# A change to a kernel

A Trainium2 kernel in raw Bass. Each change is traced through the code before it is run; then its result is given, and at the end why.

## The inputs

From the reference program:

~~~python
kernel_name = 'mk_seq_preln_d1_jaxref_r4_537309'
_drawn_inputs = setup_inputs
def setup_inputs(seed: int=0):
    np.random.seed(seed)
    _w = jnp.asarray
    def _L0_attn_setup():
        import jax, jax.numpy as jnp
        import numpy as np
        B, T, E, H = (2, 512, 256, 16)
        D = E // H
        key = jax.random.key(seed)
        k = jax.random.split(key, 6)
        return {'x': jax.random.normal(k[0], (B, T, E), dtype=jnp.float32), 'w_att_val': jax.random.normal(k[1], (H, D, D), dtype=jnp.float32) * (6.0 / D) ** 0.5, 'wv_w': jax.random.normal(k[2], (E, E), dtype=jnp.float32) * E ** (-0.5), 'wv_b': jnp.zeros((E,), dtype=jnp.float32), 'out_w': jax.random.normal(k[3], (E, E), dtype=jnp.float32) * E ** (-0.5), 'out_b': jnp.zeros((E,), dtype=jnp.float32)}
    _L0_attn_in = _L0_attn_setup()
    def _L0_ffn_setup():
        import jax, jax.numpy as jnp
        import numpy as np
        BLOCK = 16
        _GRID = jnp.array([0.0, 0.5, 1.0, 1.5, 2.0, 3.0, 4.0, 6.0], dtype=jnp.float32)
        _MID = jnp.array([0.25, 0.75, 1.25, 1.75, 2.5, 3.5, 5.0], dtype=jnp.float32)
        def fp4_quant_dequant(x):
            shape = x.shape
            xb = x.reshape(shape[:-1] + (shape[-1] // BLOCK, BLOCK))
            scale = jnp.max(jnp.abs(xb), axis=-1, keepdims=True) / 6.0
            scale = jnp.maximum(scale, jnp.float32(1e-12))
            xn = xb / scale
            idx = jnp.searchsorted(_MID, jnp.abs(xn))
            q = _GRID[idx] * jnp.sign(xn) * scale
            return q.reshape(shape)
        def fp4_linear(x, w):
            xq = fp4_quant_dequant(x)
            wq = fp4_quant_dequant(w)
            return jnp.einsum('bsk,nk->bsn', xq, wq)
        key = jax.random.key(seed)
        k1, k2, k3, k4 = jax.random.split(key, 4)
        H, I = (256, 704)
        x = jax.random.normal(k1, (4, 1024, H), dtype=jnp.float32)
        w_gate = jax.random.normal(k2, (I, H), dtype=jnp.float32) * 0.02
        w_up = jax.random.normal(k3, (I, H), dtype=jnp.float32) * 0.02
        w_down = jax.random.normal(k4, (H, I), dtype=jnp.float32) * 0.02
        return {'x': x, 'w_gate': w_gate, 'w_up': w_up, 'w_down': w_down}
    _L0_ffn_in = _L0_ffn_setup()
    _d = {'L0_attn_x': _L0_attn_in['x'], 'L0_attn_w_att_val': _L0_attn_in['w_att_val'], 'L0_attn_wv_w': _L0_attn_in['wv_w'], 'L0_attn_wv_b': _L0_attn_in['wv_b'], 'L0_attn_out_w': _L0_attn_in['out_w'], 'L0_attn_out_b': _L0_attn_in['out_b'], 'L0_ffn_w_gate': _L0_ffn_in['w_gate'], 'L0_ffn_w_up': _L0_ffn_in['w_up'], 'L0_ffn_w_down': _L0_ffn_in['w_down']}
    _x0 = _d['L0_attn_x']
    _d['L0_attn_x'] = jax.random.normal(jax.random.fold_in(jax.random.key(seed), 1), (16, 512, 256), dtype=_x0.dtype)
    del _x0
    return _d
def setup_inputs(seed=0):
    import zlib
    import numpy as np
    out = dict(_drawn_inputs(seed))
    spreads = {'L0_attn_wv_b': (0.0, 0.1), 'L0_attn_out_b': (0.0, 0.1)}
    factors = {}
    for name, (base, spread) in spreads.items():
        noise = np.random.default_rng([zlib.crc32(name.encode()), seed]).standard_normal(out[name].shape)
        drawn = base * np.exp(spread * noise) if base else spread * noise
        out[name] = jnp.asarray(drawn.astype(out[name].dtype))
    for name, factor in factors.items():
        out[name] = (out[name] * factor).astype(out[name].dtype)
    return out
~~~

## The kernel

This version passes the check below. Parts that the changes do not touch are left out, as marked.

~~~python
import concourse.bass as bass
from concourse import mybir
from contextlib import ExitStack
F32 = mybir.dt.float32
F32R = mybir.dt.float32r
ALU = mybir.AluOpType
ACT = mybir.ActivationFunctionType
AX = mybir.AxisListType
P = 128
B, T, E = 16, 512, 256
H, D = 16, 16
I = 704
TT = T // P
TILES = B * TT
HALVES = E // P
HH = H // HALVES
QUAD = 4
QUADS = H // QUAD
# ... lines 19 to 21 left out
VW = 32
KM = 4 * D
# ... lines 24 to 30 left out
def spread(ap, n):
    return ap.unsqueeze(2).broadcast_to([ap.shape[0], ap.shape[1], n])
def blocks(ap):
    return ap.rearrange("p (k n) -> p k n", n=BLK)
def normalized(dve, xn_row, x_row, mean, rstd):
    return dve.tensor_scalar(xn_row.rearrange("p (a d h) -> p a d h", d=D, h=HH),
                             x_row.rearrange("p o (a h d) -> p (o a) d h", d=D, h=HH),
                             mean, rstd, ALU.subtract, ALU.mult)
def wait(eng, semaphore, count):
    if not (isinstance(count, int) and count <= 0):
        eng.wait_ge(semaphore, count)
def rounds(eng, body, first, loop, last, unroll=2):
    for n in range(first, unroll * loop[0]):
# ... lines 44 to 49 left out
def build(nc, x, w_att, wv_w, wv_b, out_w, out_b, w_gate, w_up, w_down, out):
    def dram(name, shape, dt):
        return nc.dram_tensor(name, shape, dt, kind="Internal").ap()
    x_rows = dram("x_rows", [B, HALVES, 4, D, HH, T], F32)
    q_rows = dram("q_rows", [B, HALVES, 2, D, HH, T], F32)
    max_rows = dram("max_rows", [B * QUADS, 2 * QUAD * TT, TT, 32], F32)
# ... lines 56 to 58 left out
    with whole:
        def sb(name, shape, dt=F32, ctx=whole):
            return ctx.enter_context(nc.sbuf_tensor(name, shape, dt))
# ... lines 62 to 64 left out
        splits = sb("splits", [P, 4, HALVES, T], F32R)
# ... lines 66 to 73 left out
        sems = {n: whole.enter_context(nc.semaphore(n)) for n in
# ... lines 75 to 99 left out
def first_block(nc, ctx, x, w_att, wv_w, wv_b, out_w, out_b, w_gate, w_up, w_down,
                xn, splits, v_dense, stats, mean_var, rstd, minus_half, eps, ident, x_all, out_T, out_bias,
                x_rows, q_rows, gate_up_kept, down_kept, sems, qw_high, qw_low, vw_high, vw_low, v_bias):
    def sb(name, shape, dt=F32):
        return ctx.enter_context(nc.sbuf_tensor(name, shape, dt))
    def pb(name, shape):
        return ctx.enter_context(nc.psum_tensor(name, shape, F32))
    def sem(name):
        return ctx.enter_context(nc.semaphore(name))
# ... lines 109 to 126 left out
    turn_bank = [pb(f"turn_bank{k}", [P, 4, P]) for k in range(2)]
    x_bank = [pb(f"x_half{a}", [P, T]) for a in range(HALVES)]
    q_bank = [pb(f"q_half{a}", [P, T]) for a in range(HALVES)]
    v_bank = [pb(f"v_tiles{a}", [P, 2, E]) for a in range(2)]
# ... lines 131 to 135 left out
    x_first, gu_loaded, dn_loaded, vw_loaded, ow_loaded, qw_loaded, bias_loaded, kept = (
        sem(n) for n in ("x_first", "gu_loaded", "dn_loaded", "vw_loaded", "ow_loaded", "qw_loaded",
                         "bias_loaded", "kept"))
    ident_zero, ident_made, qw_zero, consts = sem("ident_zero"), sem("ident_made"), sem("qw_zero"), sem("consts")
    vw_ordered, turned, moved = sem("vw_ordered"), sem("turned"), sem("moved")
    qw_high_done, qw_split, vw_high_done, vw_split = (
        sem(n) for n in ("qw_high_done", "qw_split", "vw_high_done", "vw_split"))
    x_turned, xl_done, q_made, ql_done, v_made, v_done = (
        sem(n) for n in ("x0_turned", "x0_low_done", "q0_made", "q0_low_done", "v0_made", "v0_done"))
    dn_quantized = sem("dn_quantized")
    amax_done, scale_done, inverse_done, units_done, mag_done, shifted, unshifted, quantized = (
        sem(n) for n in ("amax_done", "scale_done", "inverse_done", "units_done", "mag_done", "shifted",
                         "unshifted", "quantized"))
    def chunk(tiles, at, width, first):
        flat = [t[:, :, :].rearrange("p r e -> p (r e)")[:, at:at + width] for t in tiles]
        k = slice((first + at) // BLK, (first + at + width) // BLK)
# ... lines 152 to 154 left out
    CHUNKS.append(chunk((dn, dn_units, dn_mag), 0, HALVES * I, NGU * E))
# ... lines 156 to 160 left out
    for c, (r, n) in enumerate(GU_CHUNKS):
        for a in range(HALVES):
            TURNS.append(([gu[:, k, a * P:(a + 1) * P] for k in range(r, r + n)],
                          gate_up_T[:, a, r * P:(r + n) * P], (quantized, c + 1)))
    for n in range(HALVES):
        TURNS.append(([dn[:, n, at:at + w] for at, w in FK[0:4]], down_T[:, 0:4, n * P:(n + 1) * P],
                      (dn_quantized, 1)))
    for k, (at, w) in enumerate(FK[4:]):
        TURNS.append(([dn[:, n, at:at + w] for n in range(HALVES)], down_T[0:w, 4 + k, :],
                      (dn_quantized, 1)))
    with nc.Block() as block:
        @block.sync
        def _(sp):
# ... lines 174 to 176 left out
            def store(a, dst, rows):
                for k, t in enumerate(rows):
# ... lines 179 to 210 left out
        def _(pool):
# ... lines 212 to 219 left out
            for n in range(HALVES):
                pool.tensor_copy(vw_dh[:, n, :].rearrange("p (a d h) -> p a d h", d=D, h=HH),
                                 vw[:, n, :].rearrange("p (a h d) -> p a d h", d=D, h=HH)).then_inc(vw_ordered, 1)
            pool.wait_ge(consts, 2)
            for d in range(2):
                pool.wait_ge(mv_done, TT * (d + 1))
                wait(pool, xn_done, TT * d)
                pool.tensor_tensor(rstd[:, :], mean_var[:, :, 1], eps[:, :], ALU.add).then_inc(rstd_base, 1)
# ... lines 228 to 233 left out
        def _(act):
            def move(n):
                src, dst, _ = TURNS[n]
                act.wait_ge(turned, n + 1)
                rows = dst.shape[0]
                bank = turn_bank[n % 2][0:rows, 0:len(src), :]
                if len(dst.shape) == 2:
                    bank = bank.rearrange("p n t -> p (n t)")
                elif dst.shape[1] != len(src):
                    bank = bank.rearrange("p (a n) t -> p a (n t)", a=dst.shape[1])
                act.activation(dst, bank, ACT.Copy).then_inc(moved, 1)
# ... lines 245 to 248 left out
            for k in range(HH):
                act.dma_start(qw[k:P:HH, :, k * D:(k + 1) * D], w_att[k:H:HH].rearrange("a d e -> d a e"))\
                   .then_inc(qw_loaded, 16)
            move(0)
            for a in range(HALVES):
                act.wait_ge(x_turned, a + 1)
                act.activation(xh[:, a, :], x_bank[a][:, :], ACT.Copy).then_inc(xh_done, 1)
            magnitude(0)
            for a in range(HALVES):
                act.wait_ge(q_made, a + 1)
                act.activation(qh[:, a, :], q_bank[a][:, :], ACT.Copy, scale=D ** -0.5).then_inc(qh_done, 1)
# ... lines 260 to 305 left out
        def _(dve):
            def statistics(d):
                wait(dve, mv_done, TT * d)
                for s in range(TT):
                    dve.bn_stats(stats[:, s, :], x_all[:, d * TT + s:d * TT + s + 1, :]).then_inc(bn_done, 1)
            def aggregate(d):
                dve.wait_ge(bn_done, TT * (d + 1))
                wait(dve, xn_done, TT * d)
# ... lines 314 to 329 left out
            def invert(c):
                dve.wait_ge(scale_done, c + 1)
                dve.reciprocal(CHUNKS[c][4], CHUNKS[c][3]).then_inc(inverse_done, 1)
# ... lines 333 to 346 left out
            def low_q(a):
                dve.wait_ge(qh_done, a + 1)
                dve.scalar_tensor_tensor(out=ql[:, a, :], in0=q_bank[a][:, :], scalar=D ** -0.5,
# ... lines 350 to 357 left out
            turned_cols = [qw[:, a, :].rearrange("p (h e) -> p e h", e=D) for a in range(HALVES)]
# ... lines 359 to 391 left out
            for a in range(2):
                dve.wait_ge(v_made, a + 1)
                dve.tensor_tensor(v_dense[:, 2 * a:2 * a + 2, :], v_bank[a][:, :, :],
                                  v_bias[:, :].unsqueeze(1).broadcast_to([P, 2, E]), ALU.add).then_inc(v_done, 1)
# ... lines 396 to 411 left out
def attention_block(nc, ctx, x, max_rows, xn, splits, v_dense, stats, mean_var, rstd, minus_half, eps, ident,
                    x_all, out_T, out_bias, x_rows, q_rows, gate_up_kept, down_kept, sems,
                    qw_high, qw_low, vw_high, vw_low, v_bias):
    def sb(name, shape, dt=F32):
        return ctx.enter_context(nc.sbuf_tensor(name, shape, dt))
    def pb(name, shape):
        return ctx.enter_context(nc.psum_tensor(name, shape, F32))
    def sem(name):
        return ctx.enter_context(nc.semaphore(name))
    q_stack = [sb(f"q_stack{g}", [P, PAIRS, T], F32R) for g in range(QUADS)]
    x_stack = [sb(f"x_stack{g}", [P, PAIRS, T], F32R) for g in range(QUADS)]
    max_stack = [sb(f"max_stack{u}", [P, PAIRS, T], F32R) for u in range(2)]
    max_ones = sb("max_ones", [P, 1, P], F32R)
    x_mid = sb("x_mid", [P, E])
    one = sb("one", [P, 1])
    raw = [sb(f"raw_{n}", [P, T]) for n in "xq"]
    xh, xl, qh, ql = (splits[:, k] for k in range(4))
# ... lines 429 to 435 stand in the diff
    max_cols = [sb(f"max_cols{u}", [P, 2 * QUAD * TT]) for u in range(2)]
# ... lines 437 to 443 stand in the diff
        sems[n] for n in ("bn_done", "mv_done", "rstd_base", "rstd_done", "xn_done", "xh_done",
                          "qh_done"))
    stored = [sems[f"stored{a}"] for a in range(HALVES)]
    x_loaded, ffn_loaded = sem("x_loaded"), sem("ffn_loaded")
    STACK = ROWS * 3 * 16
    pool_set, v_spread = sem("pool_set"), sem("v_spread")
    x_low, q_low, x_centred = sem("x_low"), sem("q_low"), sem("x_centred")
# ... lines 451 to 458 stand in the diff
    IN_STEP = {(0, 1): ("x0", "rows3"), (0, 3): ("q0", "x1", "turn0"), (1, 1): ("rows0",), (1, 3): ("v0", "turn1"),
               (2, 1): ("q1", "rows1"), (2, 3): ("proj0",), (3, 1): ("v1",), (3, 3): ("rows2", "proj1")}
    ALL = [kind for kinds in IN_STEP.values() for kind in kinds]
    PREPARE = ("x0", "q0", "x1", "q1", "v0", "v1")
    FINISH = ("rows3", "turn0", "turn1", "proj0", "proj1")
    BY_ACT = [kind for kind in ALL if kind[0] in "xq" or kind[:4] == "turn"]
    BY_DVE = [kind for kind in ALL if kind not in BY_ACT]
    TILES_IN_RING = []
# ... lines 467 to 476 stand in the diff
        return ring[AT[tile] % len(ring)]
    def stands(kind, b):
        if not isinstance(b, int):
            return True
        if b < 0 or b > B:
            return False
        return {0: kind not in FINISH, B - 1: kind not in PREPARE,
                B: kind in FINISH}.get(b, True)
    def use(kind, b, kinds=ALL):
        order = [k for k in kinds if stands(k, b)]
        if isinstance(b, int):
            before = sum(stands(k, n) for n in range(b) for k in kinds)
        else:
            before = len(kinds) * b - sum(k in FINISH for k in kinds)
        return before + order.index(kind)
    def uses_before(b, kinds):
        if isinstance(b, int):
            return sum(stands(k, n) for n in range(b) for k in kinds)
        return len(kinds) * b - sum(k in FINISH for k in kinds)
    def in_ring(tile, b):
        if tile is None:
            return False
        if isinstance(tile, str):
            return stands(tile, b)
# ... lines 501 to 516 stand in the diff
            n, c, probe = AT[tile], b, b if isinstance(b, int) else 2
            while True:
                n -= len(ring)
                if n < 0:
                    n, c, probe = n + len(TILES_IN_RING), c - 1, probe - 1
                if isinstance(b, int) and c < -1:
                    break
                if in_ring(TILES_IN_RING[n], c):
                    semaphore, count = emptied(TILES_IN_RING[n], c)
                    size = emptied(TILES_IN_RING[n], probe)[1]
                    if semaphore not in counts or size > sample[semaphore]:
                        counts[semaphore], sample[semaphore] = count, size
                    break
        return list(counts.items())
    def prepared(c):
# ... lines 532 to 541 stand in the diff
        return 2 * (place % ROWS) + place // ROWS
    def row_tile(tile, m):
        return tile[KM * m:KM * m + KM, :, :]
    with nc.Block() as block:
        @block.gpsimd
        def _(pool):
            def fill(n, at, value):
                wait(pool, pool_set, n)
                pool.memset(at, value).then_inc(pool_set, 1)
                return n + 1
            def set_up():
                n = 0
# ... lines 554 to 559 left out
                for k in range(QUADS):
                    n = fill(n, v[k][:, :, :, D:VW], 0.0)
                for k in range(QUADS):
                    n = fill(n, v[k][:, :, :, D:D + 1], 1.0)
                return n
            def deviation(d):
                pool.wait_ge(mv_done, TT * (d + 1))
                wait(pool, xn_done, TT * d)
                pool.tensor_tensor(rstd[:, :], mean_var[:, :, 1], eps[:, :], ALU.add).then_inc(rstd_base, 1)
                pool.wait_ge(rstd_base, d + 1)
                pool.tensor_tensor(rstd[:, :], rstd[:, :], minus_half[:, :], ALU.pow).then_inc(rstd_done, 1)
            def split_maxima(i, g, start):
                u, n = g % 2, QUAD * TT
                pool.wait_ge(m_used, n * (i + 1))
                if not start:
                    pool.wait_ge(m_turned, i - 1)
                pool.tensor_tensor(max_cols[u][:, 0:n].bitcast(F32R), neg_max[u][:, :],
                                   one[:, :].broadcast_to([P, n]), ALU.mult).then_inc(m_split, 1)
                pool.wait_ge(m_split, i + 1)
                pool.tensor_tensor(max_cols[u][:, n:2 * n].bitcast(F32R), neg_max[u][:, :],
                                   max_cols[u][:, 0:n], ALU.subtract).then_inc(m_low, 1)
            def ready_values(b, g, first):
                i = QUADS * b + g
                if not first:
                    pool.wait_ge(sum_used, uses_before(b, BY_DVE))
                pool.wait_ge(xn_done, TT * (b + 1))
                if not first:
                    pool.wait_ge(pv_done, 2 * (i - QUADS) + 2)
                at = x_all[:, bass.ds(i, 1), :].rearrange("p o e -> p (o e)")
# ... lines 589 to 599 stand in the diff
                    (raw[0], xh, xl, xh_done, x_low) if kind[0] == "x" else
                    (raw[1], qh, ql, qh_done, q_low))
                pool.wait_ge(kept_used, use(kind, b, BY_ACT) + 1)
                pool.wait_ge(stored[a], STORES * (b + 1))
                pool.tensor_tensor(high[:, a, :], at[:, :], one[:, :].broadcast_to([P, T]), ALU.mult).then_inc(high_done, 1)
                pool.wait_ge(high_done, HALVES * (b + 1) + a + 1)
                pool.tensor_tensor(low[:, a, :], at[:, :], high[:, a, :].bitcast(F32), ALU.subtract)\
                    .then_inc(low_done, 1)
            def normalize(d, s):
                if s == 0:
                    pool.wait_ge(rstd_done, d + 1)
                    pool.wait_ge(misc_ready, use("x1", d - 2) + 1)
                else:
                    pool.wait_ge(xn_done, TT * d + s)
                pool.tensor_tensor(x_mid[:, :], x_all[:, bass.ds(d * TT + s, 1), :].rearrange("p o e -> p (o e)"),
                                   mean_var[:, s, 0:1].broadcast_to([P, E]), ALU.subtract).then_inc(x_centred, 1)
                pool.wait_ge(x_centred, TT * (d - 2) + s + 1)
                pool.tensor_tensor(xn[:, s, :].rearrange("p (a d h) -> p a d h", d=D, h=HH),
                                   x_mid[:, :].rearrange("p (a h d) -> p a d h", d=D, h=HH),
                                   rstd[:, s:s + 1].unsqueeze(2).unsqueeze(3).broadcast_to([P, HALVES, D, HH]),
                                   ALU.mult).then_inc(xn_done, 1)
            def batch(b):
                first = isinstance(b, int) and b == 0
                last = isinstance(b, int) and b == B - 1
                for g in range(QUADS):
                    for j in range(TT):
                        for task in POOL_STEP.get((g, j), ()):
                            if task == "maxima":
                                if not (last and g == 3):
# ... lines 629 to 637 stand in the diff
                            elif task[:6] == "normal":
                                if prepared(b + 2):
                                    normalize(b + 2, int(task[6]))
                            elif prepared(b + 1):
                                split(task, b)
            pool.wait_ge(pool_set, set_up())
            split_maxima(0, 0, True)
            batch(0)
            with pool.Fori(1, B - 2) as b:
# ... lines 647 to 653 stand in the diff
                a, h0 = g * QUAD // HH, g * QUAD % HH
                sp.wait_ge(stored[a], STORES * (b + 1))
                for m in range(ROWS):
                    h = h0 + PAIRS * m
                    src = x_rows[bass.ds(b, 1), a, :, :, h:h + PAIRS, :]
                    sp.dma_start(row_tile(x_stack[g], m).bitcast(F32),
                                 src.rearrange("o k d h t -> (o k d) h t")).then_inc(stack_loaded[g], 16)
                    src = q_rows[bass.ds(b, 1), a, :, :, h:h + PAIRS, :]
                    for k in range(2):
                        sp.dma_start(row_tile(q_stack[g], m)[2 * D * k:2 * D * k + 2 * D, :, :].bitcast(F32),
                                     src.rearrange("o k d h t -> (o k d) h t")).then_inc(stack_loaded[g], 16)
            def store(c, a, dst, name, rows):
                sp.wait_ge(x_low if name[0] == "x" else q_low, HALVES * (c - 1) + a + 1)
                for k, t in enumerate(rows):
# ... lines 668 to 672 left out
            def batch(b):
                last = isinstance(b, int) and b == B - 1
                for g in range(QUADS):
                    i = QUADS * b + g
                    if not last:
                        if g % 2 == 0:
                            store_half(b + 1, g // 2)
                        sp.wait_ge(s_ready, QUAD * TT * (i + 1))
# ... lines 681 to 684 left out
            with sp.Fori(1, B - 2) as b:
                batch(b)
            batch(B - 2)
            sp.wait_ge(sum_used, use("v1", B - 2, BY_DVE) + 1)
# ... lines 689 to 692 left out
            batch(B - 1)
            sp.wait_ge(ffn_loaded, 16 * (1 + len(FK)))
        @block.tensor
        def _(pe):
            def max_scores(b, g, n):
# ... lines 698 to 702 left out
                for semaphore, count in room(tiles, b):
                    pe.wait_ge(semaphore, count)
                for m in range(ROWS):
                    pe.matmul(bank(tiles[m])[:, :], row_tile(q_stack[q], m)[:, p, s * P:(s + 1) * P],
                              row_tile(x_stack[q], m)[:, p, :], start=True, stop=True).then_inc(m_ready, 1)
            def key_scores(i, g, j, p, start):
                if not (start and j == 0):
                    pe.wait_ge(p_ready, QUAD * (TT * i + j - 1) + ROWS * p + ROWS)
                for m in range(ROWS):
                    pe.matmul(scores[ROWS * p + m][:, :], row_tile(x_stack[g], m)[:, p, j * P:(j + 1) * P],
                              row_tile(q_stack[g], m)[:, p, :], start=True, stop=False)
                for m in range(ROWS):
                    pe.matmul(scores[ROWS * p + m][:, :], row_tile(max_ones, m)[:, 0, :],
# ... lines 716 to 733 stand in the diff
                if kind[0] == "x":
                    pe.wait_ge(xn_done, TT * (c + 1))
                    for s in range(TT):
                        m = pe.transpose(out[:, s * P:(s + 1) * P], xn[:, s, a * P:(a + 1) * P], ident[:, :])
                elif kind[0] == "q":
                    pe.wait_ge(x_low, HALVES * (c - 1) + a + 1)
                    terms = [(qw_low, xl), (qw_low, xh), (qw_high, xl), (qw_high, xh)]
                    for k, (w, xs) in enumerate(terms):
                        m = pe.matmul(out[:, :], w[:, a, :], xs[:, a, :], start=(k == 0),
                                      stop=(k == len(terms) - 1))
                else:
                    pe.wait_ge(x_low, HALVES * c)
                    for half in range(2):
                        s = 2 * a + half
                        terms = [(xs, w, n) for xs, w in ((xl, vw_low), (xl, vw_high), (xh, vw_low), (xh, vw_high))
                                 for n in range(HALVES)]
                        for k, (xs, w, n) in enumerate(terms):
                            m = pe.matmul(out[:, half * E:(half + 1) * E], xs[:, n, s * P:(s + 1) * P], w[:, n, :],
                                          start=(k == 0), stop=(k == len(terms) - 1))
                m.then_inc(misc_ready, 1)
# ... lines 754 to 760 stand in the diff
                elif kind[:4] == "turn":
                    if a == 0:
                        pe.wait_ge(sum_used, uses_before(b, BY_DVE))
                    else:
                        pe.wait_ge(sum_used, use("rows3", b, BY_DVE) + 1)
                    for s in range(TT):
                        m = pe.transpose(out[:, s * P:(s + 1) * P], o_rows[:, s, a * P:(a + 1) * P],
                                         ident[:, :])
                else:
                    pe.wait_ge(kept_used, use("turn1", b, BY_ACT) + 1)
                    for half in range(2):
                        t = 2 * a + half
# ... lines 773 to 776 left out
            def other(kind, b):
                for semaphore, count in room([kind], b):
                    pe.wait_ge(semaphore, count)
# ... lines 780 to 783 left out
            def quad(b, g, first, last):
                i = QUADS * b + g
                start = first and g == 0
                ahead = not (last and g >= 2)
                for j in range(TT):
# ... lines 789 to 800 left out
                    for kind in IN_STEP.get((g, j), ()):
                        if stands(kind, b):
                            other(kind, b)
            def batch(b):
                for g in range(QUADS):
                    quad(b, g, isinstance(b, int) and b == 0, isinstance(b, int) and b == B - 1)
# ... lines 807 to 811 left out
            with pe.Fori(1, B - 2) as b:
                batch(b)
            batch(B - 2)
            batch(B - 1)
            weigh_values(B, 0, True)
            for kind in [kind for kind in ALL if kind in FINISH]:
                other(kind, B)
        @block.scalar
        def _(act):
            def exponentials(i, j, start):
                for k in range(QUAD):
                    act.wait_ge(s_ready, QUAD * (TT * i + j) + k + 1)
# ... lines 824 to 836 stand in the diff
            def keep(kind, c):
                a = int(kind[1])
                act.wait_ge(misc_ready, use(kind, c - 1) + 1)
                if kind[0] == "x":
                    wait(act, x_low, HALVES * (c - 1) + a)
                    act.activation(raw[0][:, :], bank(kind)[:, :], ACT.Copy).then_inc(kept_used, 1)
                else:
                    wait(act, q_low, HALVES * (c - 1) + a)
                    act.activation(raw[1][:, :], bank(kind)[:, :], ACT.Copy, scale=D ** -0.5).then_inc(kept_used, 1)
            def quad(b, g, first, last):
                i = QUADS * b + g
# ... lines 848 to 856 stand in the diff
                        if stands(kind, b) and kind[0] in "xq":
                            keep(kind, b + 1)
                    if j == 0 and not (last and g == 3):
                        store_maxima(i + 1, (g + 1) % QUADS)
                    if j == 1 and not (last and g == 3):
                        load_maxima(i + 1, (g + 1) % QUADS)
            def store_maxima(i, g):
                act.wait_ge(m_turned, i + 1)
                act.dma_start(max_rows[bass.ds(i, 1)].rearrange("o c r t -> (o r) c t"), max_turned[g % 2][:, :])\
                   .then_inc(max_stored, 16)
            def load_maxima(i, g):
                act.wait_ge(max_stored, 16 * (i + 1))
                if isinstance(i, int) and i < 2:
                    act.wait_ge(pool_set, ZEROED)
                rows = max_rows[bass.ds(i, 1)].rearrange("o (l h s) r t -> (o l) h (s r t)", l=2, h=QUAD)
                for m in range(ROWS):
                    act.dma_start(max_stack[g % 2][KM * m:KM * m + 2, :, :].bitcast(F32),
                                  rows[:, PAIRS * m:PAIRS * m + PAIRS, :]).then_inc(max_loaded[g], 16)
            def load_x(c):
                act.dma_start(x_all[:, bass.ds(TT * c, TT), :],
                             x[bass.ds(c, 1)].rearrange("o (s p) e -> p (o s) e", p=P)).then_inc(x_loaded, 16)
            def batch(b):
                if prepared(b + 2):
                    load_x(b + 2)
                for g in range(QUADS):
                    quad(b, g, isinstance(b, int) and b == 0, isinstance(b, int) and b == B - 1)
            store_maxima(0, 0)
            load_maxima(0, 0)
            batch(0)
            with act.Fori(1, B - 2) as b:
# ... lines 887 to 893 stand in the diff
        def _(dve):
            def reduce_max(i, g, k):
                n, m = divmod(k, ROWS)
                p, s = divmod(n, TT)
                at = TT * (PAIRS * m + p) + s
                tile = bank(("max", (g - 2) % QUADS, k))
                dve.wait_ge(m_ready, QUAD * TT * i + k + 1)
                dve.tensor_reduce(neg_max[g % 2][:, at:at + 1], tile[:, :],
                                  AX.X, ALU.max, negate=True).then_inc(m_used, 1)
            def turn_maxima(i, g, start):
                dve.wait_ge(m_low, i + 1)
                if not start:
                    dve.wait_ge(max_stored, 16 * (i - 1))
                dve.transpose(max_turned[g % 2][:, :], max_cols[g % 2][:, :]).then_inc(m_turned, 1)
            def statistics(d, tiles):
                wait(dve, mv_done, TT * d)
# ... lines 910 to 912 left out
            def aggregate_waits(d):
                dve.wait_ge(bn_done, TT * (d + 1))
                wait(dve, xn_done, TT * d)
            def aggregate():
                for s in range(TT):
                    dve.bn_aggr(mean_var[:, s, :], stats[:, s, :]).then_inc(mv_done, 1)
            def keep_values(kind, c):
                a = int(kind[1])
                dve.wait_ge(misc_ready, use(kind, c - 1) + 1)
                wait(dve, v_spread, QUADS * c)
                dve.tensor_tensor(v_dense[:, 2 * a:2 * a + 2, :], bank(kind)[:, :].rearrange("p (s e) -> p s e", e=E),
                                  v_bias[:, :].unsqueeze(1).broadcast_to([P, 2, E]), ALU.add)\
                   .then_inc(sum_used, 1)
            def weigh_rows(kind, b):
                g = int(kind[4])
                rows = bank(kind)[:, :].rearrange("p (s h c) -> p s h c", h=QUAD, c=VW)
                dve.wait_ge(misc_ready, use(kind, b) + 1)
                dve.reciprocal(recip[:, :, :], rows[:, :, :, D]).then_inc(recip_done, 1)
                dve.wait_ge(recip_done, QUADS * (b - (g == 3)) + g + 1)
                dst = o_rows[:, :, g * QUAD * D:(g + 1) * QUAD * D].rearrange("p s (h d) -> p s h d", d=D)
                dve.tensor_tensor(dst, rows[:, :, :, 0:D],
                                  recip[:, :, :].unsqueeze(3).broadcast_to([P, TT, QUAD, D]),
                                  ALU.mult).then_inc(sum_used, 1)
            def add_residual(kind, b):
                dve.wait_ge(misc_ready, use(kind, b) + 1)
                dve.wait_ge(bias_added, TT * b)
                at = x_all[:, bass.ds(TT * (b - 1) + 2 * int(kind[4]), 2), :]
                dve.tensor_tensor(at, bank(kind)[:, :].rearrange("p (s e) -> p s e", e=E), at, ALU.add)\
                   .then_inc(sum_used, 1)
            def other(kind, b):
                if kind[0] == "v":
                    keep_values(kind, b + 1)
                elif kind[:4] == "rows":
                    weigh_rows(kind, b)
                elif kind[:4] == "proj":
                    add_residual(kind, b)
            def quad(b, g, first, last):
# ... lines 950 to 953 left out
                for j in range(TT):
                    for s in range(TT):
# ... lines 956 to 959 left out
                        if j == 0 and s == 3 and turning:
                            turn_maxima(i + 1, (g + 1) % QUADS, first and g == 0)
                        if s == 2 and norm and (g, j) == AGGREGATE:
                            aggregate()
                    for kind in IN_STEP.get((g, j), ()):
# ... lines 965 to 968 left out
            def batch(b):
                for g in range(QUADS):
                    quad(b, g, isinstance(b, int) and b == 0, isinstance(b, int) and b == B - 1)
            for g in range(2):
                for k in range(QUAD * TT):
# ... lines 974 to 977 left out
            with dve.Fori(1, B - 2) as b:
                batch(b)
            batch(B - 2)
            batch(B - 1)
            for kind in ("rows3", "proj0", "proj1"):
                other(kind, B)
def ffn_block(nc, ctx, x_all, ident, minus_half, eps, gate_up_T, down_T, out):
    def sb(name, shape, dt=F32):
        return ctx.enter_context(nc.sbuf_tensor(name, shape, dt))
    def pb(name, shape):
        return ctx.enter_context(nc.psum_tensor(name, shape, F32))
    def sem(name):
        return ctx.enter_context(nc.semaphore(name))
# ... lines 991 to 1000 left out
    gu_bank = [pb(f"gu_bank{c}", [P, CH]) for c in range(4)]
    x_bank = pb("x_bank", [P, HALVES, P])
    h_bank = [pb(f"h_bank{k}", [P, 4, P]) for k in range(2)]
    y_bank = pb("y_bank", [P, E])
    f_bn, f_mv, f_base, f_rstd, f_xn = (sem(n) for n in ("f_bn", "f_mv", "f_base", "f_rstd", "f_xn"))
    x_step, x_mag_done, x_quantized = sem("x_step"), sem("x_mag_done"), sem("x_quantized")
    h_step, h_mag_done, h_quantized = sem("h_step"), sem("h_mag_done"), sem("h_quantized")
    x_turned, x_moved, gu_made, gate_done, h_made, h_turned, h_moved, y_made, y_added = (
        sem(n) for n in ("f_x_turned", "f_x_moved", "gu_made", "gate_done", "h_made", "h_turned",
                         "h_moved", "y_made", "y_added"))
    stored = sem("y_stored")
    MOVES = 3
    S = 6
# ... lines 1014 to 1016 left out
    with nc.Block() as block:
        @block.gpsimd
        def _(pool):
            def deviation(n, u):
                pool.wait_ge(f_mv, n + 1)
                wait(pool, f_xn, n - 1)
                pool.tensor_tensor(rstd[u][:, :], mean_var[u][:, 1:2], eps[:, 0:1], ALU.add)\
# ... lines 1024 to 1027 left out
            def scale_back(n, level, scale, out, step, freed, freed_by, done):
                pool.wait_ge(step, S * (n + 1))
                wait(pool, freed, freed_by)
                pool.tensor_tensor(blocks(out), blocks(level), spread(scale, BLK), ALU.mult).then_inc(done, 1)
            def body(n, u):
                if exists(n + 4):
                    deviation(n + 4, u)
# ... lines 1035 to 1042 left out
        def _(dve):
            def amax(n, src, scale, step, freed):
                wait(dve, freed, n - 1)
# ... lines 1046 to 1050 left out
            def invert(n, scale, inverse, step):
                dve.wait_ge(step, S * n + 2)
                dve.reciprocal(inverse, scale).then_inc(step, 1)
# ... lines 1054 to 1066 left out
            def body(n, u):
# ... lines 1068 to 1071 left out
                for k in range(2):
                    if k == 1 and has_x:
                        dve.wait_ge(f_rstd, m + 1)
                        wait(dve, x_step, S * (m - 1) - 2)
# ... lines 1076 to 1078 left out
                    if has_h:
                        dve.wait_ge(gu_made, 4 * n + 3 + k)
                        dve.wait_ge(gate_done, 2 * n + k + 1)
                        wait(dve, h_step, S * (n - 1) - 2)
# ... lines 1083 to 1102 left out
                if has_stats:
                    wait(dve, f_mv, n + 3)
                    dve.bn_stats(stats[u][:, :], x_all[:, bass.ds(n + 4, 1), :]).then_inc(f_bn, 1)
                if exists(n - 2):
                    dve.wait_ge(y_made, n - 1)
                    at = x_all[:, bass.ds(n - 2, 1), :].rearrange("p o e -> p (o e)")
                    dve.tensor_tensor(at, y_bank[:, :], at, ALU.add).then_inc(y_added, 1)
# ... lines 1110 to 1125 left out
        def _(act):
# ... lines 1127 to 1129 left out
            def body(n, u):
                if exists(n - 1):
                    for k in range(2):
# ... lines 1133 to 1135 left out
                        a = act.activation(h_T[1 - u][:, 4 * k:4 * k + full, :], h_bank[k][:, 0:full, :],
                                           ACT.Copy)
                        a.then_inc(h_moved, 1)
                        if full < len(slices):
                            w = slices[-1][1]
                            act.activation(h_T[1 - u][0:w, 4 * k + full, :], h_bank[k][0:w, full, :],
                                           ACT.Copy).then_inc(h_moved, 1)
                for k in range(2):
                    if exists(n + 1):
                        act.wait_ge(gu_made, 4 * (n + 1) + k + 1)
                        if k == 0:
                            wait(act, h_made, 2 * n)
# ... lines 1148 to 1152 left out
                if exists(n + 2):
                    act.wait_ge(x_turned, n + 3)
                    act.activation(x_T[u][:, :, :], x_bank[:, :, :], ACT.Copy).then_inc(x_moved, 1)
            rounds(act, body, *ROUNDS)
        @block.tensor
        def _(pe):
            def turn_x(n, u):
                pe.wait_ge(x_quantized, n + 1)
                wait(pe, x_moved, n)
# ... lines 1162 to 1164 left out
            def gate_up(n, u):
                pe.wait_ge(x_moved, n + 1)
                for c in range(4):
                    if c < 2:
                        wait(pe, gate_done, 2 * (n - 1) + c + 1)
                    else:
                        wait(pe, h_made, 2 * (n - 1) + c - 1)
# ... lines 1172 to 1175 left out
            def turn_h(n, u):
                pe.wait_ge(h_quantized, n + 1)
                for k in range(2):
                    wait(pe, h_moved, MOVES * (n - 1) + (1 if k == 0 else MOVES))
# ... lines 1180 to 1182 left out
            def down(n, u):
                wait(pe, y_added, n)
# ... lines 1185 to 1201 left out
        def _(sp):
            rows = out.rearrange("b (s p) e -> p (b s) e", p=P)
            with sp.Fori(0, TILES) as n:
                sp.wait_ge(y_added, n + 1)
                sp.dma_start(rows[:, bass.ds(n, 1), :], x_all[:, bass.ds(n, 1), :]).then_inc(stored, 16)
# ... lines 1207 to 1210 left out
def kernel(**inputs):
# ... lines 1212 to 1217 left out
    for name in _INS:
        a = _np.ascontiguousarray(inputs[name])
        arrays[f"in_{name}_dram"] = a
        args.append(nc.dram_tensor(f"in_{name}_dram", a.shape, _mybir.dt.from_np(a.dtype), kind="ExternalInput").ap())
    for i, (shape, dtype) in enumerate(_OUTS):
        dt = _mybir.dt.from_np(_np.dtype(dtype))
        args.append(nc.dram_tensor(f"out_{i}_dram", shape, dt, kind="ExternalOutput").ap())
# ... lines 1225 to 1228 left out
~~~

## The check

Each version is built for the chip and then run in the instruction-level simulator with its race detector on. The run must end, and the outputs must be finite and agree with the reference within bounds. A version can fail by a data race, a semaphore race, a deadlock, NaN or inf, wrong values, a read of memory that it has not written, or a refusal by the build. The simulator fills memory that was never written with NaN and refuses most reads of bytes that still belong to an earlier tile. The race detector takes semaphore waits and drains, with what follows from them, as order. Queue order serves between TensorE's matmuls and transposes, except in the row-tile case below; on another engine it does not order a compute instruction's write after an earlier compute instruction's read, whatever the distance. It also counts as data races, when nothing orders them, two engines on one PSUM bank and 32-partition quadrant, reads included; two matmuls from different row tiles of one tiling mode into one bank and quadrant; and two Pool instructions in which different Q7 cores both read or both write the same 16 partitions, the cores being counted from each operand's start partition. A wait on an engine's compute instruction covers its earlier compute instructions. Most reads of SBUF or PSUM bytes last written under another tensor's name are refused, padding included.

## Change 1, to the kernel above

~~~diff
--- before.py
+++ after.py
@@ -429,7 +429,6 @@
     v = [sb(f"v_quad{g}", [P, TT, QUAD, VW]) for g in range(QUADS)]
     probs = [sb(f"probs{j}", [P, QUAD, T]) for j in range(TT)]
     pv_rows = [sb(f"pv_rows{u}", [P, T]) for u in range(2)]
-    pv_more = sb("pv_more", [P, T])
     o_rows = sb("o_rows", [P, TT, E])
     o_T = [sb(f"o_T{a}", [P, T]) for a in range(HALVES)]
     neg_max = [sb(f"neg_max{u}", [P, QUAD * TT]) for u in range(2)]
@@ -437,7 +436,8 @@
     max_turned = [sb(f"max_turned{u}", [P, 2 * QUAD * TT]) for u in range(2)]
     recip = sb("recip", [P, TT, QUAD])
     scores = [pb(f"scores{k}", [P, T]) for k in range(QUAD)]
-    ring = [pb(f"ring{k}", [P, T]) for k in range(4)]
+    ring = [pb(f"ring{k}", [P, T]) for k in range(3)]
+    pv = pb("pv", [P, T])
     stack_loaded = [sem(f"stack_loaded{g}") for g in range(QUADS)]
     max_loaded = [sem(f"max_loaded{g}") for g in range(QUADS)]
     bn_done, mv_done, rstd_base, rstd_done, xn_done, xh_done, qh_done = (
@@ -451,8 +451,8 @@
     bias_added, max_stored = sem("bias_added"), sem("max_stored")
     m_ready, m_used, m_split, m_low, m_turned = (
         sem(n) for n in ("m_ready", "m_used", "m_split", "m_low", "m_turned"))
-    s_ready, p_ready, pv_done, pv_begun, pv_ended, pv_summed = (
-        sem(n) for n in ("s_ready", "p_ready", "pv_done", "pv_begun", "pv_ended", "pv_summed"))
+    s_ready, p_ready, pv_done, pv_saved = (
+        sem(n) for n in ("s_ready", "p_ready", "pv_done", "pv_saved"))
     misc_ready, kept_used, sum_used, recip_done = (
         sem(n) for n in ("misc_ready", "kept_used", "sum_used", "recip_done"))
     LAST = B * QUADS - 1
@@ -467,10 +467,7 @@
     for g in range(QUADS):
         for j in range(TT):
             TILES_IN_RING += [("max", g, QUAD * j + k) for k in range(QUAD)]
-            if j % 2 == 0:
-                TILES_IN_RING.append(("pv", g, j // 2))
-            else:
-                TILES_IN_RING += IN_STEP[g, j]
+            TILES_IN_RING += IN_STEP.get((g, j), ())
     TILES_IN_RING += [None] * (-len(TILES_IN_RING) % len(ring))
     AT = {tile: n for n, tile in enumerate(TILES_IN_RING) if tile}
     def bank(tile):
@@ -501,16 +498,12 @@
         if not isinstance(b, int):
             return True
         kind, g, n = tile
-        if kind == "max":
-            return 0 <= QUADS * b + g + 2 < B * QUADS and (b >= 0 or g >= 2)
-        return 0 <= QUADS * b + g + n - 1 < B * QUADS and (b < B or n == 0)
+        return 0 <= QUADS * b + g + 2 < B * QUADS and (b >= 0 or g >= 2)
     def emptied(tile, b):
         if isinstance(tile, str):
             return (kept_used, use(tile, b, BY_ACT) + 1) if tile in BY_ACT else (sum_used, use(tile, b, BY_DVE) + 1)
         kind, g, n = tile
-        if kind == "max":
-            return m_used, QUAD * TT * (QUADS * b + g + 2) + n + 1
-        return (pv_begun, QUADS * b + g + 1) if n == 1 else (pv_ended, QUADS * b + g)
+        return m_used, QUAD * TT * (QUADS * b + g + 2) + n + 1
     def room(tiles, b):
         counts, sample = {}, {}
         for tile in tiles:
@@ -532,10 +525,10 @@
         return not isinstance(c, int) or c < B
     STATS = [(1, 0), (1, 1), (1, 2), (2, 0)]
     AGGREGATE = (2, 1)
-    POOL_STEP = {(0, 0): ("maxima", "values0", "halves", "x0"), (0, 1): ("values1",), (0, 3): ("values2",),
-                 (1, 0): ("maxima", "q0", "values3"), (1, 1): ("halves", "x1"), (2, 0): ("maxima",),
-                 (2, 1): ("halves",), (2, 2): ("deviation",), (2, 3): ("q1",), (3, 0): ("maxima", "normal0"),
-                 (3, 1): ("halves", "normal1"), (3, 2): ("normal2",), (3, 3): ("normal3",)}
+    POOL_STEP = {(0, 0): ("maxima", "values0", "x0"), (0, 1): ("values1",), (0, 3): ("values2",),
+                 (1, 0): ("maxima", "q0", "values3"), (1, 1): ("x1",), (2, 0): ("maxima",),
+                 (2, 2): ("deviation",), (2, 3): ("q1",), (3, 0): ("maxima", "normal0"),
+                 (3, 1): ("normal1",), (3, 2): ("normal2",), (3, 3): ("normal3",)}
     ZEROED = 2
     POOL_SET = ZEROED + 2 + ROWS + 2 * QUADS
     def head_of(place):
@@ -589,11 +582,6 @@
                 pool.tensor_tensor(at, at, out_bias[:, :], ALU.add).then_inc(bias_added, 1)
                 pool.tensor_copy(v[g][:, :, :, 0:D], v_dense[:, :, g * QUAD * D:(g + 1) * QUAD * D]
                                  .rearrange("p s (h d) -> p s h d", d=D)).then_inc(v_spread, 1)
-            def add_halves(i, g):
-                pool.wait_ge(pv_begun, i + 1)
-                pool.wait_ge(pv_ended, i + 1)
-                pool.tensor_tensor(pv_rows[g % 2][:, :], pv_more[:, :], pv_rows[g % 2][:, :], ALU.add)\
-                    .then_inc(pv_summed, 1)
             def split(kind, b):
                 a = int(kind[1])
                 at, high, low, high_done, low_done = (
@@ -629,9 +617,6 @@
                                     split_maxima(QUADS * b + g + 1, (g + 1) % QUADS, first and g == 0)
                             elif task[:6] == "values":
                                 ready_values(b, int(task[6]), first)
-                            elif task == "halves":
-                                if not (first and g == 0):
-                                    add_halves(QUADS * b + g - 1, (g - 1) % QUADS)
                             elif task == "deviation":
                                 if prepared(b + 2):
                                     deviation(b + 2)
@@ -647,7 +632,6 @@
                 batch(b)
             batch(B - 2)
             batch(B - 1)
-            add_halves(LAST, QUADS - 1)
         @block.sync
         def _(sp):
             def load_stacks(b, g):
@@ -716,18 +700,16 @@
                               row_tile(max_stack[g % 2], m)[:, p, :], start=False, stop=True).then_inc(s_ready, 1)
             def weigh_values(b, g, second):
                 i, q = (QUADS * b + g - 1, (g - 1) % QUADS) if second else (QUADS * b + g, g)
-                tile = ("pv", g, 0 if second else 1)
                 steps = (2, 3) if second else (0, 1)
-                for semaphore, count in room([tile], b):
-                    pe.wait_ge(semaphore, count)
                 if not second:
+                    wait(pe, pv_saved, i)
                     pe.wait_ge(v_spread, i + 1)
                 for j in steps:
                     pe.wait_ge(p_ready, QUAD * (TT * i + j + 1))
                     for k in range(QUAD):
                         h = head_of(k)
-                        m = pe.matmul(bank(tile)[VW * h:VW * h + VW, :], v[q][:, j, h, :], probs[j][:, k, :],
-                                      start=(j == steps[0]), stop=(j == steps[1]))
+                        m = pe.matmul(pv[VW * h:VW * h + VW, :], v[q][:, j, h, :], probs[j][:, k, :],
+                                      start=(j == 0), stop=(j == TT - 1))
                 m.then_inc(pv_done, 1)
             def prepare(kind, c):
                 a, out = int(kind[1]), bank(kind)
@@ -754,7 +736,7 @@
             def finish(kind, b):
                 out, a = bank(kind), int(kind[4])
                 if kind[:4] == "rows":
-                    pe.wait_ge(pv_summed, QUADS * (b - (a == 3)) + a + 1)
+                    pe.wait_ge(pv_saved, QUADS * (b - (a == 3)) + a + 1)
                     for s in range(TT):
                         m = pe.transpose(out[:, s * P:(s + 1) * P], pv_rows[a % 2][:, s * P:(s + 1) * P],
                                          ident[:, :])
@@ -824,13 +806,9 @@
                     if k == 0 and j % 2 == 0 and not start:
                         act.wait_ge(pv_done, 2 * (i - 1) + 1 + j // 2)
                     act.activation(probs[j][:, k, :], scores[k][:, :], ACT.Exp).then_inc(p_ready, 1)
-            def end_half(i, g):
+            def keep_weighed(i, g):
                 act.wait_ge(pv_done, 2 * i + 2)
-                wait(act, pv_summed, i)
-                act.activation(pv_more[:, :], bank(("pv", (g + 1) % QUADS, 0))[:, :], ACT.Copy).then_inc(pv_ended, 1)
-            def begin_half(i, g):
-                act.wait_ge(pv_done, 2 * i + 1)
-                act.activation(pv_rows[g % 2][:, :], bank(("pv", g, 1))[:, :], ACT.Copy).then_inc(pv_begun, 1)
+                act.activation(pv_rows[g % 2][:, :], pv[:, :], ACT.Copy).then_inc(pv_saved, 1)
             def turn(kind, b):
                 act.wait_ge(misc_ready, use(kind, b) + 1)
                 act.activation(o_T[int(kind[4])][:, :], bank(kind)[:, :], ACT.Copy).then_inc(kept_used, 1)
@@ -848,9 +826,7 @@
                 for j in range(TT):
                     exponentials(i, j, first and g == 0)
                     if j == 0 and not (first and g == 0):
-                        end_half(i - 1, (g - 1) % QUADS)
-                    if j == 2:
-                        begin_half(i, g)
+                        keep_weighed(i - 1, (g - 1) % QUADS)
                     for kind in IN_STEP.get((g, j), ()):
                         if stands(kind, b) and kind[:4] == "turn":
                             turn(kind, b)
@@ -887,7 +863,7 @@
                 batch(b)
             batch(B - 2)
             batch(B - 1)
-            end_half(LAST, QUADS - 1)
+            keep_weighed(LAST, QUADS - 1)
             turn("turn0", B)
             turn("turn1", B)
         @block.vector
~~~

### Trace

**Step 1. Hunks in order.**
- `pv_more` is removed from SBUF.
- `ring` shrinks from four PSUM banks to three, and a fixed bank `pv` is added.
- `pv_begun`, `pv_ended` and `pv_summed` go; `pv_saved` comes.
- `TILES_IN_RING` loses its "pv" tiles; `in_ring` and `emptied` lose the pv branches.
- `POOL_STEP` loses "halves"; `add_halves` and its three call sites go.
- `weigh_values` writes `pv`, with `start=(j == 0)` and `stop=(j == TT - 1)`, and waits `pv_saved >= i` instead of `room`.
- "rows" waits on `pv_saved`.
- ACT's `end_half`/`begin_half` become `keep_weighed`, which copies `pv` into `pv_rows[g % 2]`.

**Step 2. Space.** PSUM holds 4 `scores` + 3 `ring` + 1 `pv` = 8 banks of 512 fp32, as before (4 + 4). SBUF loses 2 KiB per partition. Both fit.

**Step 3. Accumulation in `pv`.** Do the four heads' starts clear one another? Each output is `pv[VW*h:VW*h+VW, :]`, one 32-partition quadrant. The Trainium skill's PSUM page says a `first_mm` clears the bank only on the quadrants written. `head_of(k)` maps k to 0, 2, 1, 3, so each quadrant is started once at j=0. For j=1, 2, 3 start is False and adds. The group stays open while other matmuls run, but those go to `ring` and `scores`, different banks. The final `weigh_values(B, 0, True)` gives i=63, q=3, steps 2 and 3, which closes the last sum. The operands `v[q][:, j, h, :]` span all 128 partitions, so no row tiling occurs here.

**Step 4. Reuse of `pv`.** Quad i's j=0 matmul overwrites what ACT reads in `keep_weighed(i-1)`. PE waits `pv_saved >= i`; saves 0..i-1 give exactly i. For i=0 the helper skips the wait; for i=1 it needs 1; for i=63 it needs 63. In the other direction ACT waits `pv_done >= 2*i + 2`, two increments per quad, so both halves of quad i are complete. The bank never has PE writing and ACT reading together.

**Step 5. Can this wait deadlock?** `keep_weighed(i-1)` stands in ACT's quad i after `exponentials(i, 0)` and before `exponentials(i, 1)`. The first half of quad i already needs `p_ready` at 4(4i+2), which includes the j=1 exponentials. So its `pv_saved` wait adds nothing ACT has not passed. `keep_weighed` waits for the same `pv_done` value at the same place as the old `end_half`. The placement of `weigh_values` calls in PE's quad is left out, but it did not change. No cycle follows.

**Step 6. `pv_rows` overwritten too early?** Readers are the transposes rows0 at (1,1), rows1 at (2,1), rows2 at (3,3) and rows3 at the next (0,1). Writes fall at ACT's (1,0), (2,0), (3,0) and next (0,0).
- Save 4b writes `pv_rows[0]`, last read by rows2 of b-1 at (3,3). Its `pv_done` comes from a matmul issued later, in quad 4b+1.
- Save 4b+1 writes `pv_rows[1]`, read by rows3 at (0,1); the matmul waited on is in quad 4b+2.
- Save 4b+2 follows rows0, and save 4b+3 follows rows1, likewise.

The tensor-engine page says matmuls complete in program order, so each wait covers the earlier transpose.

**Step 7. Rows wait counts.** rows0 needs 4b+1, reached by save 4b at (1,0); rows1 needs 4b+2; rows2 needs 4b+3, by save 4b+2 at (3,0); rows3 in batch b needs 4b, by save 4b-1. At b=16 rows3 needs 64, and `keep_weighed(LAST)` makes 64. The data are final then, with no Pool addition needed.

**Step 8. Three-bank ring.** The list holds 64 max tiles and 14 kinds: 78, a multiple of 3, so no padding, and bank numbers agree between batches. A max pair takes adjacent places, so two row tiles write different banks. Place n+3 may use the opposite row tile in the same bank; does only queue order separate them? `room` steps back `len(ring)` and waits for the consumer of the earlier tile, so completion is established.

**Step 9. Batch boundary with symbolic b.** Places 0, 1, 2 look back at 75 (max15), 76 (rows2), 77 (proj1). At b=1, proj1 of batch 0 was never issued, though `in_ring` returns True. Is the wait too weak? `BY_DVE` has 8 kinds, 3 in FINISH: the count is 8·0 − 3 + 7 + 1 = 5. Batch 0 has five DVE uses (rows0, v0, rows1, v1, rows2), so it waits for rows2. The true former occupant is place 74, max14, reduced on DVE before rows2. The wait covers it. Integer batches 0, 14 and 15 step over missing tiles exactly; in batch 16 `in_ring` rejects max tiles and the search can reach batch 15.

**Step 10. Ring deadlock.** In quad 0: x0=8, rows3=9, max8..11=10..13, then 14..17, q0=18, x1=19, turn0=20, next max0..3=21..24. Place 11 needs x0 emptied by ACT at (0,1), after exponentials j=1, whose scores belong to PE's earlier step. Place 12 needs rows3, which DVE handles before reducing place 10; place 13 needs 10. Places 21..23 need q0, x1, turn0. Emptying x1 needs `x_low` from Pool's x0 split, yet PE's q0 already needed it. Place 24 needs 21, from the pair before. For q1 at (2,1), ACT needs Pool's q0, at Pool's (1,0), also past. Each wait names something issued earlier; the PE lines around `max_scores` are left out and unchanged.

**Step 11. Waits lost with Pool's "halves".** Did Pool lean on them? `ready_values` waits `pv_done` before writing `v`; `split` waits `kept_used` and `stored`; `deviation` waits `mv_done` and `xn_done`; `split_maxima` waits `m_used` and `m_turned`; `normalize` waits `misc_ready` for x1. ACT's lost `pv_summed` wait guarded `pv_more` only; `raw` is guarded by `x_low`/`q_low`, `probs` by `pv_done`. PE's v reads keep `v_spread`.

**Step 12. Weighing.** No fault was found. The riskiest new access is the j=0 matmul into the single `pv` bank while ACT may still copy it, closed by `wait(pe, pv_saved, i)`. Next is the tighter ring at b=1, closed by the `sum_used` count of 5. The sum is now formed in PSUM and differs only in rounding. The forecast is a pass.

Verdict before the run: it passes the check (chance of passing: 90 in 100).

### Result

The version failed with a data race.

~~~text
PsumBankConflict: PSUM bank conflict (core 0): PE WRITE(ring1) and the earlier DVE READ(ring1) both use PSUM bank 5, partitions 0-31, and nothing orders them: the earlier instruction is DVE instruction #177 and engine PE is only synchronized with DVE instructions through #176.
Prior Instruction I-4570 : DVE Reciprocal wait:S[misc_ready]>=9 out=[dt.float32@recip_set:[[16, 128], [1, 16]]] in=[dt.float32@ring1_set+16:[[512, 128], [32, 16]]]  update:S[recip_done]++1
Current Instruction I-1658 :  PE Matmult out=[dt.float32@ring1_set:[[512, 128], [1, 512]]] in=[dt.float32r@x_stack2_set+65536:[[1024, 64], [1, 512]], dt.float32r@q_stack2_set+65536:[[1024, 64], [1, 128]]] start_tensor_calc=True stop_tensor_calc=True tile_size=(64, 128) tile_position=(64, 0)  update:S[m_ready]++1
~~~

## Trying a fix

`misc_ready>=9` is `use("rows2", 0) + 1`, so the reader is the reciprocal of batch 0's rows2, at place 76, bank `ring1`. The writer on `x_stack2`, row tile 1, is max1 at place 1 of b=1. Its pair waits for places 75 and 76: `m_used` for max15, matching #176, and `sum_used` for rows2. Symbolically that is 8·0 − 3 + 6 + 1 = 4, but rows2 is batch 0's fifth DVE use. The formula subtracts all three FINISH kinds, although proj1 follows rows2. Step 9 checked only place 77. With four banks, one pair looked back at rows2 and proj1 together, whose count is 5; `ring` of three splits them. Rows2 needs count 5. Ordering proj1 first supplies it without changing counters; only places 0 to 2 look across the boundary.

~~~diff
--- before.py
+++ after.py
@@ -458,5 +458,5 @@
     LAST = B * QUADS - 1
     IN_STEP = {(0, 1): ("x0", "rows3"), (0, 3): ("q0", "x1", "turn0"), (1, 1): ("rows0",), (1, 3): ("v0", "turn1"),
-               (2, 1): ("q1", "rows1"), (2, 3): ("proj0",), (3, 1): ("v1",), (3, 3): ("rows2", "proj1")}
+               (2, 1): ("q1", "rows1"), (2, 3): ("proj0",), (3, 1): ("v1",), (3, 3): ("proj1", "rows2")}
     ALL = [kind for kinds in IN_STEP.values() for kind in kinds]
     PREPARE = ("x0", "q0", "x1", "q1", "v0", "v1")
~~~

Rows2 becomes place 77, and max2 waits for 8·0 − 3 + 7 + 1 = 5, its true count. Place 76 is proj1, absent from batch 0; `ring1` then last held max13, covered by the pair's `m_used` wait for max15. The new risk is proj1 preceding rows2 on PE and DVE. Both follow `IN_STEP`, and proj1 needs only turn1 and earlier bias adds. Space is unchanged. Left-out lines or a later fault remain the doubt; a pass is likely. Chance of passing: 85 in 100.

The patched version failed with a data race.

~~~text
RaceCondition: Single-core race (core 0)
WRITE(recip) without proper synchronization with prior op READ(recip) which is DVE instruction #1447, but this WRITE is only synchronized with DVE instructions through #1446.
Prior Instruction I-5262 : DVE TensorTensor wait:S[recip_done]>=63 out=[dt.float32@o_rows_set+128:[[1024, 128], [256, 4], [1, 64]]] in=[dt.float32@ring2_set:[[512, 128], [32, 16], [1, 16]], dt.float32@recip_set:[[16, 128], [1, 16], [0, 16]]] op=AluOpType.mult  update:S[sum_used]++1
Current Instruction I-5264 : DVE Reciprocal wait:S[misc_ready]>=214 out=[dt.float32@recip_set:[[16, 128], [1, 16]]] in=[dt.float32@ring0_set+16:[[512, 128], [32, 16]]]  update:S[recip_done]++1
~~~

### A second try, on top of the first

The first fault is gone; another, which it hid, now shows. `recip_done>=63` names rows2 of batch 15, whose multiply reads `recip`. `misc_ready>=214` names rows3 of b=16: 9 + 14·14 + 8 uses precede it. Its reciprocal overwrites `recip`, and queue order does not order that write. Formerly `weigh_values(B, 0, True)` took the pv tile at place 4 of 88; its `room` reached place 84, rows2 of batch 15, and waited for its `sum_used`. Change 1 dropped that `room` call. Rows3 now looks back in bank 0 to turn1 and waits for `kept_used` only; batch 16 has no max tiles to supply the order. The reciprocal needs the previous multiply complete: here `sum_used` at 5 + 8·14 + 6 = 123. Waiting at the reciprocal covers every rows kind without relying on the ring.

~~~diff
--- before.py
+++ after.py
@@ -904,4 +904,5 @@
                 rows = bank(kind)[:, :].rearrange("p (s h c) -> p s h c", h=QUAD, c=VW)
                 dve.wait_ge(misc_ready, use(kind, b) + 1)
+                wait(dve, sum_used, use(kind, b, BY_DVE))
                 dve.reciprocal(recip[:, :, :], rows[:, :, :, D]).then_inc(recip_done, 1)
                 dve.wait_ge(recip_done, QUADS * (b - (g == 3)) + g + 1)
~~~

The added count is the number of DVE uses before this one: 0 for rows0 of batch 0, where the helper skips it, 5 for rows3 at b=1, 123 at b=16. All come from earlier DVE instructions, so the wait cannot close a cycle. In the tail, turn0 waits for rows2, turn1 for rows3, and proj0 for proj1 of batch 15 in its bank. What remains is a fault in the unreached tail. Chance of passing: 88 in 100.

The patched version passed the check.

The run confirms that both races are gone in the simulator; the patched version was not run on a chip. Both patches cure their faults. The added wait asks more than the last multiply: it covers every earlier DVE use, so a reciprocal no longer overlaps one. The reorder was not passed alone. The first try's forecast "proj1 needs only turn1 and earlier bias adds" omits `room`, which asks for max13, or proj0 in batch 15 and in the tail. Its "only places 0 to 2 look across the boundary" holds in the loop but not in the tail, where rows3 at place 9 looks back to turn1 of batch 15.

## Why change 1 failed

The first fault follows from a rule of the code: where a symbolic batch stands for batch 0, `use` is right only for a kind that no FINISH kind of its list follows, since all of them are subtracted; from batch 1 on it is right for every kind. `rows2` stood before `proj1` and so came out one short for batch 0. Before the change, one `room` call kept the larger of the two counts and hid this.

The second follows from the check's rule that queue order on DVE does not order a write after an earlier read. The buffer `recip` had no wait of its own; the pv tile's `room` call gave it one in the tail.

On a chip the first fault could do harm: the Trainium skill's PSUM page says a TensorE write at the same time as a VectorE read of one bank and quadrant raises an error and mostly spoils the read. The matmul can also overwrite rows still needed.

The trace in hindsight. Step 9 listed "75 (max15), 76 (rows2), 77 (proj1)" as the look-backs of places 0, 1 and 2, then computed a count only for `proj1`. That closed place 2; place 1 was assumed safe, although the step's own list of five DVE uses ends in rows2. Comparing the old ring with the new would have shown that the two kinds no longer share a `room` call.

Step 8's "so completion is established" rested on `room` choosing a sufficient count, untested at the symbolic boundary. Step 12 named "the `sum_used` count of 5" as closing the ring at b = 1, which holds for place 2 and not for place 1.

Step 1 recorded that `weigh_values` no longer waits for `room`, and Step 4 checked only what that means for `pv`. Step 11 followed the waits lost with "halves", but no step asked which buffer elsewhere leaned on the lost `room` call. Step 1 also miscounts the calls of `add_halves`: the diff removes two, not three, which decides nothing here.

To carry over. When a change alters the ring length or its tile list, evaluate the symbolic wait count at the first loop trip for every wrapped place, against the increments the integer batch 0 really made, and recheck which places share one `room` call. For every wait removed, also ask which other buffers it ordered, down to the tail after the last batch.
